# A change to a kernel

A Trainium2 kernel in Tile. Each change is traced through the code before it is run; then its result is given, and at the end why.

## The kernel

This version passes the check below. Parts that the changes do not touch are left out, as marked.

~~~python
from contextlib import ExitStack
import concourse.bass as bass
import concourse.tile as tile
from concourse import mybir
from concourse.masks import make_identity
from concourse._compat import with_exitstack
F32 = mybir.dt.float32
AF = mybir.ActivationFunctionType
ALU = mybir.AluOpType
# ... lines 10 to 34 stand in the diff
    x, cond = a["x"], a["ctx_768"]
    w = {k[len("L0_xattn_"):]: v for k, v in a.items() if k.startswith("L0_xattn_")}
    B, S, D = x.shape
    T, DC = cond.shape[1:]
    DA = w["sa_wq"].shape[1]
    DF = w["ff_w2"].shape[0]
    DH = 64
    NPAIR = DA // (2 * DH)
    HP = NPAIR // 2
    NT = S // P
    GT = 4
    NG = NT // GT
    NC = D // P
    CC = DC // 2
    KP = T // 2
    KB = 32
    NB = -(-T // KB)
    VC = 2 * P
    HB = 512
    QG = 2 * KB
    QH = S // 2
    GH = QH // QG
    NK = HB // KB
# ... lines 58 to 74 stand in the diff
            t = const.tile([P, GT, D], F32, tag=f"x{b}{g}", name=f"x{b}{g}")
            nc.sync.dma_start(
                out=t, in_=x[b, g * GT * P:(g + 1) * GT * P, :].rearrange("(t p) d -> p t d", p=P)
            )
# ... lines 79 to 85 stand in the diff
        nc.scalar.dma_start(out=rows[r:r + k, :], in_=w[n].rearrange("(r p) -> r p", p=P))
# ... lines 87 to 96 stand in the diff
        nc.sync.dma_start(out=t, in_=src.rearrange("(c p) f -> p c f", p=p))
        return t
    def load_slice(name, c0, n, p):
        return load_rows(wpool, name[3:], f"{name}_{c0}", w[name][:, c0:c0 + n], p)
    wsl, wo = {}, {}
    def load_pair(kind, pr):
        p = P if kind == "sa" else CC
        wsl[kind, pr, "q"] = load_slice(kind + "_wq", pr * P, P, P)
        wsl[kind, pr, "k"] = load_slice(kind + "_wk", pr * P, P, p)
        if kind == "sa":
            wsl[kind, pr, "v"] = load_slice(kind + "_wv", pr * P, P, p)
        elif pr % 2 == 0:
            wsl[kind, pr, "v"] = load_slice(kind + "_wv", pr * P, VC, p)
    def load_out(kind):
        wo[kind] = load_rows(const, "wo", kind + "_wo", w[kind + "_wo"], P)
    load_pair("sa", 0)
    load_pair("sa", 1)
    load_out("sa")
    ident = const.tile([P, P], F32, tag="ident", name="ident")
    make_identity(nc, ident)
    eps = const.tile([P, 1], F32, tag="eps", name="eps")
    nc.gpsimd.memset(eps, EPS)
    cols = const.tile([P, n_rows], F32, tag="cols", name="cols")
    pt = mm_tile("p_rows")
# ... lines 121 to 126 stand in the diff
        st = {}
        def stats(t):
            if t == 0:
                st["mv"] = small.tile([P, NT, 2], F32, tag="mv", name=f"mv_{ln}_{b}")
            s6 = small.tile([P, 6], F32, tag="st", name=f"st_{ln}_{b}_{t}")
            nc.vector.bn_stats(s6, xt[b, t // GT][:, t % GT, :])
            nc.vector.bn_aggr(st["mv"][:, t, :], s6)
        def deviations():
            std = small.tile([P, NT], F32, tag="std", name=f"std_{ln}_{b}")
            nc.scalar.activation(std, st["mv"][:, :, 1], AF.Sqrt, bias=eps)
            st["rstd"] = small.tile([P, NT], F32, tag="rstd", name=f"rstd_{ln}_{b}")
            nc.vector.reciprocal(st["rstd"], std)
            st["off"] = small.tile([P, NT], F32, tag="off", name=f"off_{ln}_{b}")
            nc.vector.scalar_tensor_tensor(
                st["off"], st["mv"][:, :, 0], -1.0, st["rstd"], op0=ALU.mult, op1=ALU.mult
            )
            st["hT"] = p2.tile([P, NC, S], F32, tag="hT", name=f"hT_{ln}_{b}")
            hT[kind, b] = st["hT"]
# ... lines 145 to 151 stand in the diff
                    st["xn"][:, i, :], xg[:, i, :], AF.Identity,
                    bias=st["off"][:, t:t + 1], scale=st["rstd"][:, t:t + 1],
                )
        def turn(g, c):
            xg, xn = xt[b, g], st["xn"]
            if c == 0:
# ... lines 158 to 176 stand in the diff
        for c in range(NC):
            nc.tensor.matmul(
                pq, lhsT=wt[:, c, :], rhs=h[:, c, n * HB:(n + 1) * HB],
                start=(c == 0), stop=(c == NC - 1),
            )
        if mul is None:
            dk = dst.rearrange("p (h n j) -> p n h j", h=2, j=KB)[:, n * NK // 2:(n + 1) * NK // 2]
            return lambda: nc.scalar.copy(dk, pq.rearrange("p (n h j) -> p n h j", h=2, j=KB))
        return lambda: nc.scalar.activation(dst[:, n * HB:(n + 1) * HB], pq, AF.Copy, scale=mul)
    def project_self_values(v, wt, h, b, pr, n):
        pv = mm_tile(f"pv_sa{b}_{pr}_{n}")
# ... lines 188 to 194 left out
        own = slice(n * GT, (n + 1) * GT)
        def store():
            nc.scalar.copy(v[:, own, 0, :], pv.rearrange("p (t d) -> p t d", d=P))
            nc.sync.dma_start(out=v[:QG, own, 1, :], in_=v[QG:, own, 0, :])
            nc.sync.dma_start(out=v[QG:, own, 1, :], in_=v[:QG, own, 0, :])
        return store
    def self_pieces(b, pr):
        t = {}
        def start():
# ... lines 204 to 210 stand in the diff
                start()
            return project_half(t["q"], f"q_sa{b}_{pr}", wsl["sa", pr, "q"], t["h"], n, scale)
        def k(n):
            return project_half(t["k"], f"k_sa{b}_{pr}", wsl["sa", pr, "k"], t["h"], n)
        def v(n):
            return project_self_values(t["v"], wsl["sa", pr, "v"], t["h"], b, pr, n)
        return [lambda f=f, n=n: f(n) for f in (q, k, v) for n in range(2)]
    def out_piece(kind, b, half, t):
        o = oT[kind, b, half]
        py = mm_tile(f"py_{kind}{b}_{half}_{t}")
        for i in range(HP):
            nc.tensor.matmul(
                py[:, :D], lhsT=o[:, i, t * P:(t + 1) * P], rhs=wo[kind][:, half * HP + i, :],
                start=(i == 0), stop=(i == HP - 1),
            )
# ... lines 226 to 231 stand in the diff
        sc = ps_s.tile([P, 2, HB], F32, tag="s", name=f"s_{u}")
        for a4 in range(4):
            a2, h = divmod(a4, 2)
            for j in range(2):
                r = slice(j * DH, (j + 1) * DH)
                c = g * QG + a2 * KB
                nc.tensor.matmul(
                    sc[a4 * KB:(a4 + 1) * KB, j, :], lhsT=q[r, c:c + KB],
                    rhs=k[r, h * HB:(h + 1) * HB], start=True, stop=True,
                    tile_position=(j * DH, a4 * KB),
# ... lines 242 to 248 stand in the diff
                accum_out=st[:, 0, 1, i, j:j + 1],
            )
        return pr
    def exchange(st):
        for a4 in range(4):
            o4 = a4 ^ 1
            nc.sync.dma_start(
                out=st[a4 * KB:(a4 + 1) * KB, 1], in_=st[o4 * KB:(o4 + 1) * KB, 0]
            )
    def join(u, st):
        dd = small.tile([P, 2, 4], F32, tag="dd", name=f"dd_{u}")
        neg = st[:, :, 0].rearrange("p s i j -> p s (i j)")
# ... lines 261 to 263 left out
        ee = small.tile([P, 2, 4], F32, tag="ee", name=f"ee_{u}")
# ... lines 265 to 267 left out
        den = small.tile([P, 4], F32, tag="den", name=f"den_{u}")
        nc.gpsimd.tensor_tensor(den, zz[:, 0, :], zz[:, 1, :], ALU.add)
        return ee, den
    def weigh(po, v, pT, t):
        for e in range(2):
            for a2 in range(2):
                r = slice(a2 * QG, (a2 + 1) * QG)
                n = 2 * t + (e ^ a2)
                for j in range(2):
                    nc.tensor.matmul(
                        po[a2][j * DH:(j + 1) * DH, :QH // 2],
                        lhsT=v[r, t, e, j * DH:(j + 1) * DH], rhs=pT[r, j * NK + n, :],
# ... lines 280 to 458 stand in the diff
                nc.tensor.matmul(
# ... lines 460 to 619 stand in the diff
    "L0_xattn_ln3_g", "L0_xattn_ln3_b",
    "L0_xattn_sa_wq", "L0_xattn_sa_wk", "L0_xattn_sa_wv", "L0_xattn_sa_wo", "L0_xattn_sa_bo",
    "L0_xattn_ca_wq", "L0_xattn_ca_wk", "L0_xattn_ca_wv", "L0_xattn_ca_wo", "L0_xattn_ca_bo",
    "L0_xattn_ff_w1", "L0_xattn_ff_b1", "L0_xattn_ff_w2", "L0_xattn_ff_b2",
]
def kernel(**inputs):
    import numpy as _np
    import concourse.bacc as _bacc
    from concourse.bass_utils import run_bass_kernel_spmd as _run
# ... lines 629 to 642 left out
~~~

## The check

Each version is built for the chip and then run in the instruction-level simulator with its race detector on. The run must end, and the outputs must be finite and agree with the reference within bounds. A version can fail by a data race, a semaphore race, a deadlock, NaN or inf, wrong values, a read of memory that it has not written, or a refusal by the build. The simulator fills memory that was never written with NaN and refuses most reads of bytes that still belong to an earlier tile. Tile gives a tile its slot at its first write; tiles of one tag take their slots in the order in which the code first writes them, while other ready work may be reordered; a deadlock over slots is found when the kernel is built. The race detector takes semaphore waits and drains, with what follows from them, as order. Queue order serves between TensorE's matmuls and transposes, except in the row-tile case below; on another engine it does not order a compute instruction's write after an earlier compute instruction's read, whatever the distance. It also counts as data races, when nothing orders them, two engines on one PSUM bank and 32-partition quadrant, reads included; two matmuls from different row tiles of one tiling mode into one bank and quadrant; and two Pool instructions in which different Q7 cores both read or both write the same 16 partitions, the cores being counted from each operand's start partition. A wait on an engine's compute instruction covers its earlier compute instructions. Most reads of SBUF or PSUM bytes last written under another tensor's name are refused, padding included.

## Change 1, to the kernel above

~~~diff
--- before.py
+++ after.py
@@ -10,25 +10,6 @@
 AX = mybir.AxisListType
 P = 128
 EPS = 1e-5
-class Pipeline:
-    def __init__(self):
-        self.now = 0
-        self.waiting = []
-    def later(self, steps, fn):
-        self.waiting.append((self.now + steps, fn))
-    def step(self, fn):
-        fn()
-        self.now += 1
-        self._run()
-    def _run(self):
-        due = [w for w in self.waiting if w[0] <= self.now]
-        self.waiting = [w for w in self.waiting if w[0] > self.now]
-        for _, fn in due:
-            fn()
-    def drain(self):
-        while self.waiting:
-            self.now += 1
-            self._run()
 @with_exitstack
 def tile_transformer_block(ctx: ExitStack, tc: tile.TileContext, a: dict, out: bass.AP):
     nc = tc.nc
@@ -58,17 +39,22 @@
     TG = HB // T
     NF = DF // P
     SH = GH // 2
+    TF = 2
     LAG = SH // 2
     scale = DH ** -0.5
     const = ctx.enter_context(tc.tile_pool(name="const", bufs=1))
     wpool = ctx.enter_context(tc.tile_pool(name="w", bufs=2))
     p2 = ctx.enter_context(tc.tile_pool(name="p2", bufs=2))
     small = ctx.enter_context(tc.tile_pool(name="small", bufs=4))
+    pt_ = ctx.enter_context(tc.tile_pool(name="pt", bufs=2))
+    pp_ = ctx.enter_context(tc.tile_pool(name="pp", bufs=6))
     ps_s = ctx.enter_context(tc.tile_pool(name="ps_s", bufs=2, space=bass.MemoryType.PSUM))
-    ps_m = ctx.enter_context(tc.tile_pool(name="ps_m", bufs=4, space=bass.MemoryType.PSUM))
-    pools = {}
+    ps_m = ctx.enter_context(tc.tile_pool(name="ps_m", bufs=2, space=bass.MemoryType.PSUM))
+    ps_o = ctx.enter_context(tc.tile_pool(name="ps_o", bufs=2, space=bass.MemoryType.PSUM))
     def mm_tile(name):
         return ps_m.tile([P, HB], F32, tag="mm", name=name)
+    def sum_tile(name):
+        return ps_o.tile([P, HB], F32, tag="po", name=name)
     xt = {}
     for b in range(B):
         for g in range(NG):
@@ -79,7 +65,7 @@
             xt[b, g] = t
     names = ["ln1_g", "ln1_b", "ln2_g", "ln2_b", "ln3_g", "ln3_b", "ff_b1"]
     n_rows = sum(w[n].shape[0] // P for n in names)
-    rows = const.tile([n_rows, P], F32, tag="rows", name="rows")
+    rows = pp_.tile([n_rows, P], F32, tag="P", name="rows")
     row_of, r = {}, 0
     for n in names:
         k = w[n].shape[0] // P
@@ -87,10 +73,11 @@
         row_of[n] = r
         r += k
     bias = {}
-    for n in ("sa_bo", "ca_bo", "ff_b2"):
-        t = const.tile([P, D], F32, tag=n, name=n)
-        nc.scalar.dma_start(out=t, in_=w[n].partition_broadcast(P))
-        bias[n] = t
+    def load_bias(n):
+        bias[n] = p2.tile([P, D], F32, tag="bias", name=n)
+        nc.scalar.dma_start(out=bias[n], in_=w[n].partition_broadcast(P))
+    load_bias("sa_bo")
+    load_bias("ca_bo")
     def load_rows(pool, tag, name, src, p):
         c = src.shape[0] // p
         t = pool.tile([p, c, src.shape[1]], F32, tag=tag, name=name)
@@ -121,6 +108,8 @@
     nc.tensor.transpose(pt[:, :n_rows], rows, ident[:n_rows, :n_rows])
     nc.vector.tensor_copy(cols, pt[:, :n_rows])
     hT, vs, qk, oT = {}, {}, {}, {}
+    spare = {"bank": mm_tile}
+    added = set()
     def norm_pieces(kind, b):
         ln, bo = {"sa": ("ln1", "sa_bo"), "ca": ("ln2", "ca_bo"), "ff": ("ln3", "ff_b2")}[kind]
         g0, b0 = row_of[ln + "_g"], row_of[ln + "_b"]
@@ -145,7 +134,7 @@
         def normalize(g, i0):
             xg = xt[b, g]
             if i0 == 0:
-                st["xn"] = pools["p"].tile([P, GT, D], F32, tag="P", name=f"xn_{ln}_{b}_{g}")
+                st["xn"] = pp_.tile([P, GT, D], F32, tag="P", name=f"xn_{ln}_{b}_{g}")
             for i in range(i0, i0 + 2):
                 t = g * GT + i
                 nc.scalar.activation(
@@ -158,19 +147,23 @@
                 nc.gpsimd.tensor_tensor(
                     xg, xg, bias[bo].unsqueeze(1).to_broadcast([P, GT, D]), ALU.add
                 )
-            ph = mm_tile(f"ph_{ln}_{b}_{g}_{c}")
+            ph = spare["bank"](f"ph_{ln}_{b}_{g}_{c}")
             for i in range(GT):
                 nc.tensor.transpose(
                     ph[:, i * P:(i + 1) * P], xn[:, i, c * P:(c + 1) * P], ident
                 )
-            nc.scalar.activation(
+            return lambda: nc.scalar.activation(
                 st["hT"][:, c, g * GT * P:(g + 1) * GT * P], ph, AF.Identity,
                 bias=cols[:, b0 + c:b0 + c + 1], scale=cols[:, g0 + c:g0 + c + 1],
             )
-        pieces = [lambda t=t: stats(t) for t in range(NT)] + [deviations]
+        after = {"sa": None, "ca": "sa", "ff": "ca"}[kind]
+        pieces = [
+            (False, [(after, b, half, t) for half in range(2) if after], lambda t=t: stats(t))
+            for t in range(NT)
+        ] + [(False, (), deviations)]
         for g in range(NG):
-            pieces += [lambda g=g, i0=i0: normalize(g, i0) for i0 in range(0, GT, 2)]
-            pieces += [lambda g=g, c=c: turn(g, c) for c in range(NC)]
+            pieces += [(False, (), lambda g=g, i0=i0: normalize(g, i0)) for i0 in range(0, GT, 2)]
+            pieces += [(True, (), lambda g=g, c=c: turn(g, c)) for c in range(NC)]
         return pieces
     def project_half(dst, name, wt, h, n, mul=None):
         pq = mm_tile(f"p{name}_{n}")
@@ -204,7 +197,7 @@
             t["h"] = hT["sa", b]
             t["q"] = p2.tile([P, S], F32, tag="QT", name=f"q_sa{b}_{pr}")
             t["k"] = p2.tile([P, S], F32, tag="KT", name=f"k_sa{b}_{pr}")
-            t["v"] = pools["sa"].tile([P, NT, 2, P], F32, tag="V", name=f"v_sa{b}_{pr}")
+            t["v"] = pt_.tile([P, NT, 2, P], F32, tag="V", name=f"v_sa{b}_{pr}")
             qk["sa", b, pr] = (t["q"], t["k"], t["v"])
         def q(n):
             if n == 0:
@@ -226,6 +219,7 @@
         xs = xt[b, t // GT][:, t % GT, :]
         def add():
             nc.vector.tensor_tensor(xs, py[:, :D], xs, ALU.add)
+            added.add((kind, b, half, t))
         add.adds = True
         return add
     def scores(u, q, k, g):
@@ -242,7 +236,7 @@
                 )
         return sc
     def exponents(u, sc, st, i):
-        pr = pools["p"].tile([P, 2, HB], F32, tag="P", name=f"p_{u}")
+        pr = pp_.tile([P, 2, HB], F32, tag="P", name=f"p_{u}")
         for j in range(2):
             nc.scalar.activation(
                 pr[:, j, :], sc[:, j, :], AF.Exp, bias=st[:, 0, 0, i, j:j + 1],
@@ -280,179 +274,195 @@
                         start=(t == 0 and e == 0), stop=(t == NT - 1 and e == 1),
                         tile_position=(a2 * QG, j * DH),
                     )
-    def self_attention():
-        units = [(b, pr) for b in range(B) for pr in range(NPAIR)]
-        slots = 2 * SH * len(units)
-        work, side = [], []
-        stores, adds, joins, groups = [], [], [], []
-        halves = {}
-        def run(piece):
-            s = piece()
-            if s is not None:
-                (adds if getattr(s, "adds", False) else stores).append(s)
-        def scale_groups(u, st, members):
-            ee, den = join(u, st)
-            def reciprocals():
-                rd = small.tile([P, 4], F32, tag="rd", name=f"rd_{u}")
-                nc.vector.reciprocal(rd, den)
-                for i, pr in enumerate(members):
-                    for j in range(2):
-                        c = 2 * i + j
-                        nc.gpsimd.tensor_scalar(
-                            pr[:, j, :], pr[:, j, :], rd[:, c:c + 1], ee[:, 0, c:c + 1],
-                            op0=ALU.mult, op1=ALU.mult,
-                        )
-                    groups.append(pr)
-            return reciprocals
-        def turn_groups(p):
-            h, g = divmod(p, SH)
-            if g == 0:
-                halves[h] = pools["sa"].tile([P, 2 * NK, QH // 2], F32, tag="pT", name=f"pT_{h}")
+    work, outs = [], []
+    side = []
+    stores, adds = [], []
+    def run(piece):
+        done = piece()
+        if done is not None:
+            (adds if getattr(done, "adds", False) else stores).append(done)
+    def flush(queue):
+        for fn in queue:
+            fn()
+        queue.clear()
+    def run_work(n, n_side, bank=None):
+        for _ in range(min(n, len(work))):
+            run(work.pop(0))
+            n -= 1
+        for _ in range(min(n_side, len(side))):
+            needs_bank, needs, fn = side[0]
+            if needs_bank and not bank and n == 0 or not added.issuperset(needs):
+                break
+            if needs_bank and not bank:
+                n -= 1
+            spare["bank"] = bank or mm_tile
+            run(fn)
+            side.pop(0)
+        for _ in range(min(n, len(outs))):
+            run(outs.pop(0))
+    def out_pieces(kind, b, half, tiles):
+        outs.extend(lambda t=t: out_piece(kind, b, half, t) for t in tiles)
+    units = [(b, pr) for b in range(B) for pr in range(NPAIR)]
+    NU = len(units)
+    SA = 2 * SH * NU
+    joins, groups, halves = [], [], {}
+    def scale_groups(u, st, members):
+        ee, den = join(u, st)
+        def reciprocals():
+            rd = small.tile([P, 4], F32, tag="rd", name=f"rd_{u}")
+            nc.vector.reciprocal(rd, den)
+            for i, pr in enumerate(members):
+                for j in range(2):
+                    c = 2 * i + j
+                    nc.gpsimd.tensor_scalar(
+                        pr[:, j, :], pr[:, j, :], rd[:, c:c + 1], ee[:, 0, c:c + 1],
+                        op0=ALU.mult, op1=ALU.mult,
+                    )
+                groups.append(pr)
+        return reciprocals
+    def turn_groups(p):
+        h, g = divmod(p, SH)
+        if g == 0:
+            halves[h] = pt_.tile([P, 2 * NK, QH // 2], F32, tag="pT", name=f"pT_{h}")
+        for i in range(2):
+            c = (2 * g + i) * KB
+            nc.vector.transpose(
+                halves[h][:, :, c:c + KB], groups.pop(0).rearrange("p j (n k) -> p (j n) k", k=KB)
+            )
+    def self_values(h, part):
+        b, pr = units[h // 2]
+        if part == 0:
+            halves[h, "po"] = [sum_tile(f"po_{h}_{a2}") for a2 in range(2)]
+            if pr % HP == 0 and h % 2 == 0:
+                oT["sa", b, pr // HP] = pt_.tile([P, HP, S], F32, tag="oT", name=f"o_sa{b}_{pr}")
+        po = halves[h, "po"]
+        for t in range(NT // 2 * part, NT // 2 * (part + 1)):
+            weigh(po, qk["sa", b, pr][2], halves[h], t)
+        if part == 0:
+            return None
+        dst = oT["sa", b, pr // HP][:, pr % HP, (h % 2) * QH:(h % 2 + 1) * QH]
+        def store():
+            for a2 in range(2):
+                nc.scalar.copy(
+                    dst.rearrange("p (g a i) -> p g a i", a=2, i=KB)[:, :, a2, :],
+                    po[a2][:, :QH // 2].rearrange("p (g i) -> p g i", i=KB),
+                )
+        return store
+    def self_first(p):
+        b, pr = units[p // (2 * SH)]
+        g = p % (2 * SH)
+        q, k, _ = qk["sa", b, pr]
+        st = small.tile([P, 2, 2, 2, 2], F32, tag="st8", name=f"st_{p}")
+        sc = [scores(f"{p}_{i}", q, k, 2 * g + i) for i in range(2)]
+        for i in range(2):
+            nc.vector.tensor_reduce(st[:, 0, 0, i, :], sc[i], AX.X, ALU.max, negate=True)
+        def then():
+            members = [exponents(f"{p}_{i}", sc[i], st, i) for i in range(2)]
+            late = scale_groups(*joins.pop(0)) if joins else None
+            exchange(st)
+            joins.append((p, st, members))
+            return late
+        return then
+    def self_beside(ui):
+        if ui + 2 < NU:
+            load_pair("sa", units[ui + 2][1])
+        else:
+            load_pair("ca", ui + 2 - NU)
+        nxt = self_pieces(*units[ui + 1]) if ui + 1 < NU else cross_pieces(*units[0])
+        if ui + 1 < NU:
+            work.extend(nxt)
+        else:
+            work.extend(nxt[:2])
+            side.extend((False, (), lambda: None) for _ in range(SH - 1))
+            side.append((False, (), lambda: work.extend(nxt[2:])))
+        if ui >= HP:
+            ob, oh = divmod((ui - HP) // HP, 2)
+            t0 = (ui % HP) * 2
+            out_pieces("sa", ob, oh, (t0, t0 + 1))
+        if ui == 1:
+            side.extend(norm_pieces("sa", 1))
+        if ui == NPAIR:
+            side.extend(context_pieces())
+        if ui == NPAIR + HP:
+            side.extend(norm_pieces("ca", 0))
+    def self_drain(p):
+        late = scale_groups(*joins.pop(0)) if joins else None
+        if p - LAG < SA:
+            turn_groups(p - LAG)
+        if late:
+            late()
+        h, hg = divmod(p, SH)
+        if hg >= LAG and h - 1 < 2 * NU:
+            run(lambda: self_values(h - 1, hg - LAG))
+    CG = [(t, min(TG, NT - t)) for t in range(0, NT, TG)]
+    CA = len(CG) * NU
+    ctxT = const.tile([CC, 2, B * T], F32, tag="ctxT", name="ctxT")
+    crossed, pTc = {}, {}
+    def context_pieces():
+        t = {}
+        def load(b):
+            t[b] = pp_.tile([KP, 2, DC], F32, tag="P", name=f"cn{b}")
+            nc.sync.dma_start(out=t[b], in_=cond[b].rearrange("(t p) d -> p t d", p=KP))
+        def turn(b, c):
+            pc = spare["bank"](f"pc{b}{c}")
             for i in range(2):
-                c = (2 * g + i) * KB
-                nc.vector.transpose(
-                    halves[h][:, :, c:c + KB], groups.pop(0).rearrange("p j (n k) -> p (j n) k", k=KB)
-                )
-        def value_piece(h, part):
-            b, pr = units[h // 2]
-            if part == 0:
-                halves[h, "po"] = [mm_tile(f"po_{h}_{a2}") for a2 in range(2)]
-                if pr % HP == 0 and h % 2 == 0:
-                    oT["sa", b, pr // HP] = pools["sa"].tile(
-                        [P, HP, S], F32, tag="oT", name=f"o_sa{b}_{pr // HP}"
-                    )
-            po = halves[h, "po"]
-            for t in range(NT // 2 * part, NT // 2 * (part + 1)):
-                weigh(po, qk["sa", b, pr][2], halves[h], t)
-            if part == 0:
-                return None
-            dst = oT["sa", b, pr // HP][:, pr % HP, (h % 2) * QH:(h % 2 + 1) * QH]
-            def store():
-                for a2 in range(2):
-                    nc.scalar.copy(
-                        dst.rearrange("p (g a i) -> p g a i", a=2, i=KB)[:, :, a2, :],
-                        po[a2][:, :QH // 2].rearrange("p (g i) -> p g i", i=KB),
-                    )
-            return store
-        def beside(ui):
-            if ui + 2 < len(units):
-                load_pair("sa", units[ui + 2][1])
-            if ui + 1 < len(units):
-                nb, npr = units[ui + 1]
-                work.extend(self_pieces(nb, npr))
-            if ui >= HP:
-                ob, oh = divmod((ui - HP) // HP, 2)
-                t0 = (ui % HP) * 2
-                work.extend(lambda t=t: out_piece("sa", ob, oh, t) for t in (t0, t0 + 1))
-            if ui == 1:
-                side.extend(norm_pieces("sa", 1))
-            if ui == NPAIR + HP:
-                side.extend(norm_pieces("ca", 0))
-        with tc.manual_schedule():
-            for p in range(slots + SH + 1):
-                ui, g = divmod(p, 2 * SH)
-                h, hg = divmod(p, SH)
-                more = p < slots
-                late = None
-                if more:
-                    b, pr = units[ui]
-                    if g == 0:
-                        beside(ui)
-                    q, k, _ = qk["sa", b, pr]
-                    st = small.tile([P, 2, 2, 2, 2], F32, tag="st8", name=f"st_{p}")
-                    sc = [scores(f"{p}_{i}", q, k, 2 * g + i) for i in range(2)]
-                    for i in range(2):
-                        nc.vector.tensor_reduce(
-                            st[:, 0, 0, i, :], sc[i], AX.X, ALU.max, negate=True
-                        )
-                for store in stores:
-                    store()
-                stores.clear()
-                if more:
-                    members = [exponents(f"{p}_{i}", sc[i], st, i) for i in range(2)]
-                if joins:
-                    late = scale_groups(*joins.pop(0))
-                if more:
-                    exchange(st)
-                    joins.append((p, st, members))
-                if 0 <= p - LAG < slots:
-                    turn_groups(p - LAG)
-                for add in adds:
-                    add()
-                adds.clear()
-                if late:
-                    late()
-                if hg >= LAG:
-                    if 0 <= h - 1 < 2 * len(units):
-                        run(lambda: value_piece(h - 1, hg - LAG))
-                else:
-                    for _ in range(2):
-                        if work:
-                            run(work.pop(0))
-                if side:
-                    run(side.pop(0))
-        for t in range(NT):
-            out_piece("sa", B - 1, 1, t)()
-        for piece in norm_pieces("ca", B - 1):
-            piece()
-    flip = [0]
-    def evacuate(dst, src):
-        flip[0] ^= 1
-        if flip[0]:
-            nc.scalar.copy(dst, src)
-        else:
-            nc.vector.tensor_copy(dst, src)
-    def load_context():
-        ctxT = pools["c"].tile([CC, 2, B * T], F32, tag="ctxT", name="ctxT")
-        for b in range(B):
-            cn = pools["p"].tile([KP, 2, DC], F32, tag="P", name=f"cn{b}")
-            nc.scalar.dma_start(out=cn, in_=cond[b].rearrange("(t p) d -> p t d", p=KP))
-            for c in range(2):
-                pc = mm_tile(f"pc{b}{c}")
-                for t in range(2):
-                    nc.tensor.transpose(
-                        pc[:CC, t * KP:(t + 1) * KP], cn[:, t, c * CC:(c + 1) * CC],
-                        ident[:KP, :KP],
-                    )
-                evacuate(ctxT[:, c, b * T:(b + 1) * T], pc[:CC, :T])
-        return ctxT
-    def project_values(b, n, ctxT):
-        v = pools["c"].tile([P, NB, VC], F32, tag="V", name=f"v_ca{b}_{n}")
-        nc.gpsimd.memset(v[:, NB - 1, :], 0.0)
-        for t in range(0, T, P):
-            m = min(P, T - t)
-            vn = pools["c"].tile([P, VC], F32, tag="vn", name=f"vn{b}_{n}_{t}")
-            pv = mm_tile(f"pv_ca{b}_{t}_{n}")
+                nc.tensor.transpose(
+                    pc[:CC, i * KP:(i + 1) * KP], t[b][:, i, c * CC:(c + 1) * CC], ident[:KP, :KP]
+                )
+            return lambda: nc.scalar.copy(ctxT[:, c, b * T:(b + 1) * T], pc[:CC, :T])
+        return [f for b in range(B) for f in (
+            (False, (), lambda b=b: load(b)), (False, (), lambda: None),
+            (True, (), lambda b=b: turn(b, 0)), (True, (), lambda b=b: turn(b, 1)))]
+    def cross_pieces(b, pr):
+        t = {}
+        def q(n):
+            if n == 0:
+                t["q"] = p2.tile([P, S], F32, tag="QT", name=f"q_ca{b}_{pr}")
+                t["k"] = p2.tile([P, T], F32, tag="KT", name=f"k_ca{b}_{pr}")
+            return project_half(t["q"], f"q_ca{b}_{pr}", wsl["ca", pr, "q"], hT["ca", b], n, scale)
+        def keys(n, pk):
             for c in range(2):
                 nc.tensor.matmul(
-                    pv[:m, :VC], lhsT=ctxT[:, c, b * T + t:b * T + t + m],
-                    rhs=wsl["ca", 2 * n, "v"][:, c, :], start=(c == 0), stop=(c == 1),
-                )
-            evacuate(vn[:m, :], pv[:m, :VC])
-            for k in range(0, m, KB):
-                r = min(KB, m - k)
-                for a4 in range(P // KB):
-                    nc.sync.dma_start(
-                        out=v[a4 * KB:a4 * KB + r, (t + k) // KB, :], in_=vn[k:k + r, :]
-                    )
-        return v
-    def project_cross(b, pr, ctxT):
-        q = p2.tile([P, S], F32, tag="QT", name=f"q_ca{b}_{pr}")
-        for n in range(S // HB):
-            project_half(q, f"q_ca{b}_{pr}", wsl["ca", pr, "q"], hT["ca", b], n, scale)()
-        k = p2.tile([P, T], F32, tag="KT", name=f"k_ca{b}_{pr}")
-        pk = mm_tile(f"pk_ca{b}_{pr}")
-        for c in range(2):
-            nc.tensor.matmul(
-                pk[:, :T], lhsT=wsl["ca", pr, "k"][:, c, :],
-                rhs=ctxT[:, c, b * T:(b + 1) * T], start=(c == 0), stop=(c == 1),
-            )
-        evacuate(k, pk[:, :T])
-        if pr % 2 == 0:
-            vs["ca", b] = project_values(b, pr // 2, ctxT)
-        qk["ca", b, pr] = (q, k, vs["ca", b], pr % 2 * P)
-    def cross_softmax(u, q, k, t0, nt):
-        sc = ps_s.tile([P, 2, HB], F32, tag="s", name=f"sc_{u}")
+                    pk[:, n:n + T], lhsT=wsl["ca", pr, "k"][:, c, :],
+                    rhs=ctxT[:, c, b * T:(b + 1) * T], start=(c == 0), stop=(c == 1),
+                )
+            return lambda: nc.scalar.copy(t["k"], pk[:, n:n + T])
+        def values(t0, pv):
+            v = vs["ca", b]
+            m = min(P, T - t0)
+            for c in range(2):
+                nc.tensor.matmul(
+                    pv[:m, :VC], lhsT=ctxT[:, c, b * T + t0:b * T + t0 + m],
+                    rhs=wsl["ca", pr, "v"][:, c, :], start=(c == 0), stop=(c == 1),
+                )
+            def store():
+                vn = pp_.tile([P, VC], F32, tag="P", name=f"vn{b}_{pr}_{t0}")
+                nc.scalar.copy(vn[:m, :], pv[:m, :VC])
+                for k in range(0, m, KB):
+                    r = min(KB, m - k)
+                    for a4 in range(P // KB):
+                        nc.sync.dma_start(
+                            out=v[a4 * KB:a4 * KB + r, (t0 + k) // KB, :], in_=vn[k:k + r, :]
+                        )
+            return store
+        def first():
+            if pr % 2 == 0:
+                vs["ca", b] = pt_.tile([P, NB, VC], F32, tag="V", name=f"v_ca{b}_{pr}")
+                nc.gpsimd.memset(vs["ca", b][:, NB - 1, :], 0.0)
+            qk["ca", b, pr] = (t["q"], t["k"], vs["ca", b], pr % 2 * P)
+            pk = mm_tile(f"pk_ca{b}_{pr}")
+            todo = [values(0, pk)] if pr % 2 == 0 else []
+            todo.append(keys(VC, pk))
+            return lambda: [fn() for fn in todo]
+        def second():
+            return values(P, mm_tile(f"pv_ca{b}_{pr}"))
+        return [lambda: q(0), lambda: q(1), first] + ([second] if pr % 2 == 0 else [])
+    def cross_first(c):
+        ui, n = divmod(c, len(CG))
+        b, pr = units[ui]
+        t0, nt = CG[n]
+        q, k, _, _ = qk["ca", b, pr]
+        sc = ps_s.tile([P, 2, HB], F32, tag="s", name=f"sc_{c}")
         for i in range(nt):
             for j in range(2):
                 r = slice(j * DH, (j + 1) * DH)
@@ -460,160 +470,221 @@
                     sc[:, j, i * T:(i + 1) * T], lhsT=q[r, (t0 + i) * P:(t0 + i + 1) * P],
                     rhs=k[r, :], start=True, stop=True,
                 )
-        neg = small.tile([P, 2, TG], F32, tag="neg", name=f"neg_{u}")
+        neg = small.tile([P, 2, TG], F32, tag="neg", name=f"neg_{c}")
         nc.vector.tensor_reduce(
             neg[:, :, :nt], sc[:, :, :nt * T].rearrange("p j (i k) -> p j i k", k=T), AX.X, ALU.max,
             negate=True,
         )
-        pr = pools["p"].tile([P, 2, TG, NB * KB], F32, tag="P", name=f"p_{u}")
-        nc.gpsimd.memset(pr[:, :, :, T:], 0.0)
-        den = small.tile([P, 2, TG], F32, tag="den", name=f"den_{u}")
-        for j in range(2):
-            for i in range(nt):
-                nc.scalar.activation(
-                    pr[:, j, i, :T], sc[:, j, i * T:(i + 1) * T], AF.Exp,
-                    bias=neg[:, j, i:i + 1], accum_out=den[:, j, i:i + 1],
-                )
-        rden = small.tile([P, 2, TG], F32, tag="rden", name=f"rden_{u}")
-        nc.vector.reciprocal(rden[:, :, :nt], den[:, :, :nt])
-        for j in range(2):
-            for i in range(nt):
-                nc.gpsimd.tensor_scalar(
-                    pr[:, j, i, :T], pr[:, j, i, :T], rden[:, j, i:i + 1], 1.0,
-                    op0=ALU.mult, op1=ALU.mult,
-                )
-        return pr
-    def cross_transpose(pr, pT, t0, nt):
+        def then():
+            pr_ = pp_.tile([P, 2, TG, NB * KB], F32, tag="P", name=f"p_{c}")
+            nc.gpsimd.memset(pr_[:, :, :, T:], 0.0)
+            den = small.tile([P, 2, TG], F32, tag="den", name=f"den_{c}")
+            for j in range(2):
+                for i in range(nt):
+                    nc.scalar.activation(
+                        pr_[:, j, i, :T], sc[:, j, i * T:(i + 1) * T], AF.Exp,
+                        bias=neg[:, j, i:i + 1], accum_out=den[:, j, i:i + 1],
+                    )
+            def late():
+                rden = small.tile([P, 2, TG], F32, tag="rden", name=f"rden_{c}")
+                nc.vector.reciprocal(rden[:, :, :nt], den[:, :, :nt])
+                for j in range(2):
+                    for i in range(nt):
+                        nc.gpsimd.tensor_scalar(
+                            pr_[:, j, i, :T], pr_[:, j, i, :T], rden[:, j, i:i + 1], 1.0,
+                            op0=ALU.mult, op1=ALU.mult,
+                        )
+                crossed[c] = pr_
+            return late
+        return then
+    def cross_turn(c):
+        ui, n = divmod(c, len(CG))
+        t0, nt = CG[n]
+        pr_ = crossed.pop(c)
         for j in range(2):
             nc.vector.transpose(
-                pT[:, j, :, t0 * KB:(t0 + nt) * KB].rearrange("p n (i q) -> p i n q", q=KB),
-                pr[:, j, :nt, :].rearrange("p i (n k) -> p i n k", k=KB),
-            )
-    def cross_values(u, pT, v, v0, dst):
-        po = [mm_tile(f"po_{u}_{a4}") for a4 in range(P // KB)]
+                pTc["ring"][:, ui % 3, j, :, t0 * KB:(t0 + nt) * KB].rearrange(
+                    "p n (i q) -> p i n q", q=KB),
+                pr_[:, j, :nt, :].rearrange("p i (n k) -> p i n k", k=KB),
+            )
+    def cross_values(ui, part):
+        b, pr = units[ui]
+        _, _, v, v0 = qk["ca", b, pr]
+        if part == 0 and pr % HP == 0:
+            oT["ca", b, pr // HP] = pt_.tile([P, HP, S], F32, tag="oT", name=f"o_ca{b}_{pr}")
+        quarters = (2 * part, 2 * part + 1)
+        po = {a4: sum_tile(f"poc_{ui}_{a4}") for a4 in quarters}
         for n in range(NB):
-            for a4 in range(P // KB):
+            for a4 in quarters:
                 r = slice(a4 * KB, (a4 + 1) * KB)
                 for j in range(2):
                     nc.tensor.matmul(
                         po[a4][j * DH:(j + 1) * DH, :NT * KB],
-                        lhsT=v[r, n, v0 + j * DH:v0 + (j + 1) * DH], rhs=pT[r, j, n, :],
-                        start=(n == 0), stop=(n == NB - 1),
+                        lhsT=v[r, n, v0 + j * DH:v0 + (j + 1) * DH],
+                        rhs=pTc["ring"][r, ui % 3, j, n, :], start=(n == 0), stop=(n == NB - 1),
                         tile_position=(a4 * KB, j * DH),
                     )
-        for a4 in range(P // KB):
-            for half in range(2):
-                evacuate(
-                    dst[half].rearrange("p (t a q) -> p t a q", a=P // KB, q=KB)[:, :, a4, :],
-                    po[a4][:, half * GT * KB:(half + 1) * GT * KB].rearrange(
-                        "p (t q) -> p t q", q=KB),
-                )
-    def cross_out(b, g):
-        for i in range(GT):
-            py = mm_tile(f"py_ca{b}_{g}_{i}")
-            for pr in range(NPAIR):
+        dst = oT["ca", b, pr // HP][:, pr % HP, :].rearrange(
+            "p (t a q) -> p t a q", a=P // KB, q=KB)
+        def store():
+            for a4 in quarters:
+                nc.vector.tensor_copy(
+                    dst[:, :, a4, :], po[a4][:, :NT * KB].rearrange("p (t q) -> p t q", q=KB)
+                )
+        return store
+    def cross_beside(ui):
+        if ui + 2 < NU:
+            load_pair("ca", units[ui + 2][1])
+        if ui + 1 < NU:
+            work.extend(cross_pieces(*units[ui + 1]))
+        if ui == 4:
+            load_out("ca")
+            side.extend(norm_pieces("ca", B - 1))
+        if ui > HP:
+            ob, oh = divmod((ui - HP - 1) // HP, 2)
+            t0 = ((ui - HP - 1) % HP) * 2
+            out_pieces("ca", ob, oh, (t0, t0 + 1))
+        if ui == NPAIR + HP + 1:
+            side.extend(norm_pieces("ff", 0))
+    def cross_drain(c):
+        n = c - 2
+        if 0 <= n < CA:
+            cross_turn(n)
+    def cross_weigh(c):
+        for part in range(2):
+            ui, n = divmod(c - len(CG) - 2 - part, len(CG))
+            if n == 0 and 0 <= ui < NU:
+                run(lambda: cross_values(ui, part))
+    NBL = NT // TF
+    FF = B * NBL * NF
+    gated, sums = [], {}
+    def load_gated():
+        wf = pt_.tile([P, 2 * NK, QH // 2], F32, tag="pT", name="wf").rearrange("p a b -> p (a b)")
+        n1 = NC * 2 * DF
+        w1 = wf[:, :n1].rearrange("p (c f) -> p c f", c=NC)
+        w2 = wf[:, n1:n1 + NF * D].rearrange("p (f d) -> p f d", f=NF)
+        for c in range(NC):
+            nc.sync.dma_start(out=w1[:, c, :], in_=w["ff_w1"][c * P:(c + 1) * P, :])
+        nc.sync.dma_start(out=w2, in_=w["ff_w2"].rearrange("(f p) d -> p f d", p=P))
+        return w1, w2
+    def gate_slot(k):
+        blk, f = divmod(k, NF)
+        b, t0 = divmod(blk * TF, NT)
+        b1 = row_of["ff_b1"]
+        h = hT["ff", b]
+        if f == 0:
+            sums[blk, "u"] = pt_.tile([P, NF, TF * P], F32, tag="V", name=f"u{blk}")
+        pa = ps_s.tile([P, 2, HB], F32, tag="s", name=f"pa{k}")
+        for half in (1, 0):
+            for c in range(NC):
                 nc.tensor.matmul(
-                    py[:, :D], lhsT=oT["ca", b, g][:, pr, i * P:(i + 1) * P], rhs=wo["ca"][:, pr, :],
-                    start=(pr == 0), stop=(pr == NPAIR - 1),
-                )
-            xs = xt[b, g][:, i, :]
-            nc.vector.tensor_tensor(xs, py[:, :D], xs, ALU.add)
-    def cross_attention():
-        pipe = Pipeline()
-        ctxT = load_context()
-        units = [(b, pr) for b in range(B) for pr in range(NPAIR)]
-        def prepare(ui):
-            b, pr = units[ui]
-            project_cross(b, pr, ctxT)
-            if ui + 1 < len(units):
-                load_pair("ca", units[ui + 1][1])
-        def finish(b):
-            for g in range(NG):
-                cross_out(b, g)
-            for piece in norm_pieces("ff", b):
-                piece()
-        prepare(0)
-        for ui, (b, pr) in enumerate(units):
-            q, k, v, v0 = qk.pop(("ca", b, pr))
-            if pr == 0:
-                for g in range(NG):
-                    oT["ca", b, g] = pools["c"].tile(
-                        [P, NPAIR, GT * P], F32, tag="oT", name=f"o_ca{b}_{g}"
-                    )
-            pT = pools["c"].tile([P, 2, NB, NT * KB], F32, tag="pT", name=f"pT_ca{b}_{pr}")
-            groups = [(t, min(TG, NT - t)) for t in range(0, NT, TG)]
-            for n, (t0, nt) in enumerate(groups):
-                u = f"ca{b}_{pr}_{t0}"
-                last = n == len(groups) - 1
-                if last and ui + 1 < len(units):
-                    prepare(ui + 1)
-                def step(u=u, t0=t0, nt=nt, last=last, q=q, k=k, v=v, v0=v0, pT=pT, b=b, pr=pr):
-                    probs = cross_softmax(u, q, k, t0, nt)
-                    pipe.later(1, lambda: cross_transpose(probs, pT, t0, nt))
-                    if last:
-                        dst = [oT["ca", b, g][:, pr, :] for g in range(NG)]
-                        pipe.later(2, lambda: cross_values(u, pT, v, v0, dst))
-                pipe.step(step)
-            if ui == 0:
-                load_out("ca")
-                pools["w1"] = [
-                    load_rows(pools["c"], f"w1_{c}", f"ff_w1_{c}", w["ff_w1"][c * P:(c + 1) * P, :], P)
-                    for c in range(NC)
-                ]
-                pools["w2"] = load_rows(pools["c"], "w2", "ff_w2", w["ff_w2"], P)
-            if pr == NPAIR - 1:
-                pipe.later(3, lambda b=b: finish(b))
-        pipe.drain()
-    def feed_forward():
-        b1 = row_of["ff_b1"]
-        w1, w2 = pools["w1"], pools["w2"]
-        for b in range(B):
-            h = hT["ff", b]
-            for g in range(NG):
-                uT = pools["c"].tile([P, NF, GT * P], F32, tag="oT", name=f"u{b}_{g}")
-                tok = slice(g * GT * P, (g + 1) * GT * P)
-                for f in range(NF):
-                    pa = ps_s.tile([P, 2, HB], F32, tag="s", name=f"pa{b}_{g}_{f}")
-                    for half in (1, 0):
-                        for c in range(NC):
-                            nc.tensor.matmul(
-                                pa[:, half, :],
-                                lhsT=w1[c][:, 0, half * DF + f * P:half * DF + (f + 1) * P],
-                                rhs=h[:, c, tok], start=(c == 0), stop=(c == NC - 1),
-                            )
-                    gate = pools["p"].tile([P, HB], F32, tag="P", name=f"gate{b}_{g}_{f}")
-                    nc.scalar.activation(
-                        gate, pa[:, 1, :], AF.Gelu, bias=cols[:, b1 + NF + f:b1 + NF + f + 1]
-                    )
-                    nc.vector.scalar_tensor_tensor(
-                        uT[:, f, :], pa[:, 0, :], cols[:, b1 + f:b1 + f + 1], gate,
-                        op0=ALU.add, op1=ALU.mult,
-                    )
-                for i in range(GT):
-                    py = mm_tile(f"pf{b}_{g}_{i}")
-                    for f in range(NF):
-                        nc.tensor.matmul(
-                            py[:, :D], lhsT=uT[:, f, i * P:(i + 1) * P], rhs=w2[:, f, :],
-                            start=(f == 0), stop=(f == NF - 1),
-                        )
-                    xs = xt[b, g][:, i, :]
-                    nc.vector.tensor_tensor(xs, py[:, :D], xs, ALU.add)
-                nc.sync.dma_start(
-                    out=out[b, tok, :].rearrange("(t p) d -> p t d", p=P), in_=xt[b, g]
-                )
-    with tc.tile_pool(name="sa", bufs=2) as sa, tc.tile_pool(name="pa", bufs=6) as pa_:
-        pools["sa"], pools["p"] = sa, pa_
-        for piece in norm_pieces("sa", 0):
-            piece()
-        for piece in self_pieces(0, 0):
-            piece()()
-        self_attention()
-        load_pair("ca", 0)
-    with tc.tile_pool(name="c", bufs=2, reuse_waits="tile") as pc_, tc.tile_pool(
-            name="pc", bufs=5, reuse_waits="tile") as pp_:
-        pools["c"], pools["p"] = pc_, pp_
-        cross_attention()
-        feed_forward()
+                    pa[:, half, :TF * P],
+                    lhsT=w1[:, c, half * DF + f * P:half * DF + (f + 1) * P],
+                    rhs=h[:, c, t0 * P:(t0 + TF) * P], start=(c == 0), stop=(c == NC - 1),
+                )
+        gate = pp_.tile([P, TF * P], F32, tag="P", name=f"gate{k}")
+        nc.scalar.activation(
+            gate, pa[:, 1, :TF * P], AF.Gelu, bias=cols[:, b1 + NF + f:b1 + NF + f + 1]
+        )
+        nc.vector.scalar_tensor_tensor(
+            sums[blk, "u"][:, f, :], pa[:, 0, :TF * P], cols[:, b1 + f:b1 + f + 1], gate,
+            op0=ALU.add, op1=ALU.mult,
+        )
+        gated.append(k)
+    def sum_slot():
+        k = gated.pop(0)
+        blk, f = divmod(k, NF)
+        b, t0 = divmod(blk * TF, NT)
+        if f == 0:
+            sums[blk] = [sum_tile(f"pf{blk}_{i}") for i in range(TF)]
+        for i in range(TF):
+            nc.tensor.matmul(
+                sums[blk][i][:, :D], lhsT=sums[blk, "u"][:, f, i * P:(i + 1) * P], rhs=w2[:, f, :],
+                start=(f == 0), stop=(f == NF - 1),
+            )
+        if f < NF - 1:
+            return None
+        def store():
+            for i in range(TF):
+                t = t0 + i
+                xs = xt[b, t // GT][:, t % GT, :]
+                nc.vector.tensor_tensor(xs, sums[blk][i][:, :D], xs, ALU.add)
+            t = t0 % GT
+            nc.sync.dma_start(
+                out=out[b, t0 * P:(t0 + TF) * P, :].rearrange("(t p) d -> p t d", p=P),
+                in_=xt[b, t0 // GT][:, t:t + TF, :],
+            )
+        return store
+    with tc.manual_schedule():
+        for _, _, piece in norm_pieces("sa", 0):
+            run(piece)
+            flush(stores)
+        first = self_pieces(*units[0])
+        for piece in first[:4]:
+            run(piece)
+            flush(stores)
+        work.extend(first[4:])
+        for p in range(SA):
+            if p % (2 * SH) == 0:
+                self_beside(p // (2 * SH))
+            then = self_first(p)
+            flush(stores)
+            late = then()
+            if p >= LAG:
+                turn_groups(p - LAG)
+            flush(adds)
+            if late:
+                late()
+            h, hg = divmod(p, SH)
+            if hg < LAG:
+                run_work(2, 1, sum_tile)
+            else:
+                if h > 0:
+                    run(lambda: self_values(h - 1, hg - LAG))
+                run_work(0, 1, mm_tile)
+        for c in range(CA):
+            if c == 0:
+                pTc["ring"] = pt_.tile(
+                    [P, 2 * NK, QH // 2], F32, tag="pT", name="pT_ca"
+                ).rearrange("p a b -> p (a b)")[:, :3 * 2 * NB * NT * KB].rearrange(
+                    "p (u j n q) -> p u j n q", u=3, j=2, n=NB)
+            if c == SH + 1:
+                out_pieces("sa", B - 1, 1, range(NT))
+            if c == SH + LAG:
+                w1, w2 = load_gated()
+                load_bias("ff_b2")
+            if c % len(CG) == 0:
+                cross_beside(c // len(CG))
+            then = cross_first(c)
+            flush(stores)
+            late = then()
+            if c <= SH:
+                self_drain(SA + c)
+            cross_drain(c)
+            flush(adds)
+            late()
+            cross_weigh(c)
+            run_work(2, 3, sum_tile if c % len(CG) == 1 else None)
+        for k in range(FF):
+            c = CA + k
+            gate_slot(k)
+            flush(stores)
+            if k == 3 * len(CG):
+                side.extend(norm_pieces("ff", B - 1))
+            cross_drain(c)
+            flush(adds)
+            cross_weigh(c)
+            if k == 0:
+                out_pieces("ca", B - 1, 0, range(NT - TF, NT))
+            if k == len(CG) + 2:
+                out_pieces("ca", B - 1, 1, range(NT))
+            if k >= len(CG) + 2:
+                for _ in range(min(2, len(gated) - 1)):
+                    run(sum_slot)
+            run_work(2, 1)
+        while gated:
+            run(sum_slot)
+            flush(stores)
 _INS = [
     "x", "ctx_768",
     "L0_xattn_ln1_g", "L0_xattn_ln1_b", "L0_xattn_ln2_g", "L0_xattn_ln2_b",
~~~

### Trace

1. The hunks, in order.
- `Pipeline` is removed.
- `TF = 2` is added. Pools are now `pt`(2), `pp`(6), `ps_s`(2), `ps_m`(4 to 2) and `ps_o`(2).
- `rows` moves to tag "P", and biases move to a two-slot tag "bias".
- `turn` takes its bank from `spare["bank"]` and returns its evacuation. Side pieces carry needs, and `added` records finished adds.
- Self-attention becomes `self_first`, `self_values` and `self_drain`.
- Context and cross attention become pieces. Cross probabilities go to a ring of three in a "pT" tile.
- Feed-forward becomes `gate_slot` and `sum_slot`. Its weights sit in the other "pT" slot and `u` sits in tag "V".
- The attention and feed-forward phases run under one `manual_schedule`.

2. Sizes. `range(2)` with HB=512 gives S=1024, NT=8, NG=2, GH=8, SH=4, LAG=2. The old out pieces take `t0 = (ui % HP) * 2` and must cover eight tiles, so HP=4 and NPAIR=8. With B=2, NU=16 and SA=128. D=256 and DF=1024 suit the earlier tiles. `values(P, ...)` needs T>128, and the ring needs NB≤5. T=154 is taken, giving TG=3, CG of 3, CA=48 and FF=64. The exact inputs are not printed.

3. PSUM: `ps_s` takes 2×2 banks, `ps_m` 2 and `ps_o` 2, which makes 8. It closes at the limit.

4. SBUF bytes per partition:
- const: x 16384, wo 8192, ctxT 2464, ident 512, eps 32, cols 128 = 27712.
- w: 2×4096 = 8192.
- p2: 2×(8192+4096+4096+1024) = 34816.
- pt: 2×(8192+32768+16384) = 114688.
- pp: 6×4096 = 24576.
- small: about 512×4 = 2048.

The total is 212032, against 212992 for the Trainium skill's roughly 208 KiB usable (SBUF page). It fits by under 1 KiB. One small tag stands in left-out lines, so some risk stays.

5. Prologue. `first[:4]` runs q and k; the v pieces wait in `work`. `self_beside(0)` then calls `load_pair("sa", 2)`, whose "wv" tile needs pair 0's slot before unit 0's v matmuls are traced. Is this a deadlock? The DMA waits on the sync queue. PE goes through the p=0 scores to the v matmuls, which need hT, wv0 and a free mm bank, none of them from a later sync DMA. No engine cycle forms.

6. Does the builder allow a first write traced ahead of the old tile's last read? The old loop did that: six "P" slots hold groups p-2, p-1 and p, while a side `xn` takes a seventh. `exponents(p)` was traced before `turn_groups(p - LAG)`, and that version passes. Such a crossing is therefore not harmful by itself; it is harmful when data and engine queues form a cycle. Step 5 closes.

7. mm and po banks in the self loop. At hg=0,1 `run_work(2, 1, sum_tile)` writes two mm tiles and at most one po tile, which are evacuated by the next step's flushes. At hg=2 `self_values` writes two po tiles, held until the flush at the next hg=0. Side pieces at hg=2,3 use mm. The two po slots are never asked for a third live tile.

8. "V" and "pT" at the handover. The side queue delays cross unit 0's `first` to p=124; unit 14's values finish at p=123, so the Pool memset finds a slot. v of unit 15 is read at c=2,3 and `v_ca0_2` is first written at c=4. The "pT" of h=30 is read last at p=127; the ring is first written at c=2, by `cross_turn(0)`. h=31 is read at c=2,3, and `wf` is loaded at c=6. w1 and w2 take 4096+2048 elements of 8192. This closes.

9. Group queues at the seam. c=0 turns group 126, appended at p=127; its late call appends 127, which c=1 turns. `joins` holds one entry at c=0 and none after. No pop meets an empty list.

10. The one-slot "wo". Sa outs enter at c=5: two run at c=5, one at c=7, two at c=8 and two at c=11. `load_out("ca")` comes at c=12 with tile 7 left for c=13. The load waits on sync; PE's unit 5 projections use weights queued before it, so PE reaches tile 7. Ca outs start at ui=5. No cycle here either.

11. Ring. Unit u is turned at c=3u+2..3u+4 and read at 3u+5 and 3u+6; unit u+3 overwrites from 3u+11. The view needs 7680 of 8192 elements. `cross_values` gives each a4 its own po tile, so the two row tiles of one part do not share a bank. That meets the Trainium skill's PSUM rule on row tiles. Two tiles are live per part, and part 1's store is flushed at c≡1 mod 3. There `run_work` lends `sum_tile` to at most two turns, since norm pieces come n,n,t,t.

12. `pk` holds values in columns 0:256 and keys in 256:410. Each accumulation finishes before the next start. That start clears bits, not data, as the Trainium skill says of PSUM, so the finished values survive.

13. Normalization order. Norm ca 0 starts at p=96, after the (sa,0,1) adds end near p=94. Norm ca 1 starts at c=12: tile 7 is added at c=14, before stats(7) in `run_work`; the turns end at c=17, and unit 8 projects at c=21. Norm ff 0 starts at c=39 and ends near c=44, before k=0. `issuperset(needs)` guards each stats piece. `ff_b2` replaces `sa_bo`, last read in norm sa 1, so that slot is free.

14. "P" in the cross phase: three `pr_`, one xn and up to two vn make six. At c=0 there are four self groups and one `pr_`. The Pool memset does not wait on its own later work.

15. Feed-forward. `u0` follows `v_ca1_4`, read last at c=45; `u1` at k=8 follows unit 15's values at k=2,3. Sums start at k=5: 0,1; 2,3; 4,5; then 6,7 at k=8. The store is flushed at k=9 before sum 8 writes new po tiles. After that one sum runs per step, and the last loop flushes each store. `u2` at k=16 finds u0 read. The ca(1,1) outs enter at k=5, after unit 15's store at k=4. Norm ff 1 is needed only at k=32.

16. No access was found unordered, unwritten or over its slots. The riskiest new access is the pair 2 "wv" load before unit 0's v matmuls; it closes because those matmuls wait on nothing behind that load on sync. The thin SBUF margin comes second. A pass is forecast.

Verdict before the run: it passes the check (chance of passing: 73 in 100).

### Result

The version passed the check. It also gave the right result on a Trainium2 chip.

## Why change 1 passed

A near version deadlocked:

~~~text
DeadlockException: Deadlock detected!
Tile v_ca0_0_9185 (needed by I-9186, InstMemset from kernel.py::403) is waiting for a slot of tag 'V' of pool 'pt' (bufs=2); all of that tag's slots are held by v_sa1_6_7962, v_sa1_7_8590.
Tile s_123_0_9362 (needed by I-9363, InstMatmult from kernel.py::225) is waiting for a slot of tag 's' of pool 'ps_s' (bufs=2); all of that tag's slots are held by s_122_0_9253, s_122_1_9262.
If the tiles on a line above must be live at the same time, raise bufs= for their tag or give some of them another tag.
  line 688, in kernel: with tile.TileContext(nc) as tc:
~~~

From that version to this one (the hunks that bear on the fault; 13 others are left out):

~~~diff
--- before.py
+++ after.py
@@ -278,12 +286,21 @@
             fn()
         queue.clear()
-    def run_work(n):
+    def run_work(n, n_side, bank=None):
         for _ in range(min(n, len(work))):
             run(work.pop(0))
-    def run_side(n):
-        for _ in range(min(n, len(side))):
-            run(side.pop(0))
+            n -= 1
+        for _ in range(min(n_side, len(side))):
+            needs_bank, needs, fn = side[0]
+            if needs_bank and not bank and n == 0 or not added.issuperset(needs):
+                break
+            if needs_bank and not bank:
+                n -= 1
+            spare["bank"] = bank or mm_tile
+            run(fn)
+            side.pop(0)
+        for _ in range(min(n, len(outs))):
+            run(outs.pop(0))
     def out_pieces(kind, b, half, tiles):
-        work.extend(lambda t=t: out_piece(kind, b, half, t) for t in tiles)
+        outs.extend(lambda t=t: out_piece(kind, b, half, t) for t in tiles)
     units = [(b, pr) for b in range(B) for pr in range(NPAIR)]
     NU = len(units)
@@ -352,8 +369,11 @@
         else:
             load_pair("ca", ui + 2 - NU)
+        nxt = self_pieces(*units[ui + 1]) if ui + 1 < NU else cross_pieces(*units[0])
         if ui + 1 < NU:
-            work.extend(self_pieces(*units[ui + 1]))
+            work.extend(nxt)
         else:
-            work.extend(cross_pieces(*units[0]))
+            work.extend(nxt[:2])
+            side.extend((False, (), lambda: None) for _ in range(SH - 1))
+            side.append((False, (), lambda: work.extend(nxt[2:])))
         if ui >= HP:
             ob, oh = divmod((ui - HP) // HP, 2)
@@ -399,8 +420,4 @@
                 t["q"] = p2.tile([P, S], F32, tag="QT", name=f"q_ca{b}_{pr}")
                 t["k"] = p2.tile([P, T], F32, tag="KT", name=f"k_ca{b}_{pr}")
-                if pr % 2 == 0:
-                    vs["ca", b] = pt_.tile([P, NB, VC], F32, tag="V", name=f"v_ca{b}_{pr}")
-                    nc.gpsimd.memset(vs["ca", b][:, NB - 1, :], 0.0)
-                qk["ca", b, pr] = (t["q"], t["k"], vs["ca", b], pr % 2 * P)
             return project_half(t["q"], f"q_ca{b}_{pr}", wsl["ca", pr, "q"], hT["ca", b], n, scale)
         def keys(n, pk):
@@ -430,4 +447,8 @@
             return store
         def first():
+            if pr % 2 == 0:
+                vs["ca", b] = pt_.tile([P, NB, VC], F32, tag="V", name=f"v_ca{b}_{pr}")
+                nc.gpsimd.memset(vs["ca", b][:, NB - 1, :], 0.0)
+            qk["ca", b, pr] = (t["q"], t["k"], vs["ca", b], pr % 2 * P)
             pk = mm_tile(f"pk_ca{b}_{pr}")
             todo = [values(0, pk)] if pr % 2 == 0 else []
@@ -619,8 +638,9 @@
             h, hg = divmod(p, SH)
             if hg < LAG:
-                run_work(2)
-            elif h > 0:
-                run(lambda: self_values(h - 1, hg - LAG))
-            run_side(1)
+                run_work(2, 1, sum_tile)
+            else:
+                if h > 0:
+                    run(lambda: self_values(h - 1, hg - LAG))
+                run_work(0, 1, mm_tile)
         for c in range(CA):
             if c == 0:
~~~

The easiest place to break is the first write of `v_ca0_0`, a Pool memset on tag "V" (two slots). In the near version it stood in `q(0)`, traced at p=120. Both slots were held by `v_sa1_6` and `v_sa1_7`, as the message says. `v_sa1_6` is read last by `self_values(29, 1)` at p=123.

The likely cycle, beyond what the message prints:
- Pool stops at I-9186, so `join` for group 120, traced at p=121, waits.
- VectorE stops at the `reciprocal` that needs its `den`, so `tensor_reduce` of p=122 waits.
- `exponents` of p=122 waits, and `s_122_0` and `s_122_1` keep their slots.
- TensorE stops at `s_123_0`, ahead of the values of p=123.

In this version the tile and memset stand in `first()`. At ui=15 only `nxt[:2]` enters `work`. `range(SH - 1)` gives three empty side pieces, taken at p=120, 121 and 122. The piece `work.extend(nxt[2:])` runs at p=123 after `run(lambda: self_values(h - 1, hg - LAG))`, so the memset is traced at p=124. `side` is empty beforehand, since the 17 pieces of ca norm 0 run at p=96 to 112. The rule follows from the in-order engines and from the check's account of slots: an in-order engine must not wait for a slot whose last reader needs that engine's later work.

The trace in hindsight. The forecast was right. Step 8 decided it, with the right numbers: the memset after p=123, at p=124. It gave only the trace order and never followed Pool, VectorE and TensorE into the cycle that an earlier memset closes.

Step 16 is false in its ranking: "The riskiest new access is the pair 2 "wv" load". The near run shows the riskiest is the "V" memset.

Recounted and holding: about 212032 bytes, outs at c=5, 7, 8, 11 and 13, norm turns ending at c=17 and c=44, and sums from k=5. Step 2 took T=154 and the other sizes by inference; step 4 estimated the small tags. The pass settles the SBUF margin and the slot doubts of steps 5, 6, 10 and 14.

To carry over. When a software pipeline hands a tag to a new phase, find the step of the old tile's last read. Place the new tile's first write after it in the trace, raise `bufs=` or give the new tile another tag, or show that the old tile's last read is not itself, and does not need, later work of an engine held by that write.
